# A change to a kernel

A Trainium2 kernel in raw Bass. Each change is traced through the code before it is run; then its result is given, and at the end why.

## The inputs

From the reference program:

~~~python
kernel_name = 'mk_flamingo_gated_d1_seqx_r8_79acd5'
~~~

The reference program's inputs, by name, type and shape:

~~~text
x: float32 [2, 512, 128]
ctx_1024: float32 [2, 154, 128]
g_xattn: float32 [1]
g_ffn: float32 [1]
L0_xattn_Wq: float32 [128, 128]
L0_xattn_Wk: float32 [128, 128]
L0_xattn_Wv: float32 [128, 128]
L0_xattn_Wo: float32 [128, 128]
L0_ffn_Wr: float32 [128, 8]
L0_ffn_W1: float32 [8, 128, 512]
L0_ffn_b1: float32 [8, 512]
L0_ffn_W2: float32 [8, 512, 128]
L0_ffn_b2: float32 [8, 128]
~~~

## The kernel

This version passes the check below. Parts that the changes do not touch are left out, as marked.

~~~python
from contextlib import ExitStack
import concourse.bass as bass
from concourse import mybir
F32 = mybir.dt.float32
F32R = mybir.dt.float32r
BF16 = mybir.dt.bfloat16
F16 = mybir.dt.float16
U32 = mybir.dt.uint32
ALU = mybir.AluOpType
ACT = mybir.ActivationFunctionType
AX = mybir.AxisListType
P = 128
B, S, D = 2, 512, 128
C = 154
H, HD = 16, 8
T = B * S
NT = T // P
QT = S // P
# ... lines 19 to 21 left out
E, F = 8, 512
FC = F // P
TOPK = 2
CAP = max(1, int(T * 1.25 / E))
SLOTS = TOPK * CAP
ST = -(-SLOTS // P)
STORED = E - 2
PLACES = (E * SLOTS // P + 1) * P
LAST = SLOTS - (ST - 1) * P
# ... lines 31 to 36 left out
NG = 4 * B
VW = 32
ONES_AT = (2 * HD, HD + 1)
SPLIT_FIRST = 4
ON_CHIP = 2
PICKED = 3
PRODUCTS = ((0, 0), (0, 1), (1, 0))
def groups_of_heads(qt):
    if qt == 0:
        return [(4 * n, 4, P) for n in range(4)]
    return [(0, 3, C), (3, 3, C), (6, 3, C), (9, 3, C), (12, 2, C), (14, 2, C)]
def build(nc, x, ctxT, gx, gf, wqT, wkT, wvT, woT, wr, w1, b1T, w2, b2T, out):
    with ExitStack() as stack:
        def sb(name, shape, dt=F32):
            return stack.enter_context(nc.sbuf_tensor(name, shape, dt))
        def psum(name, shape, dt=F32):
            return stack.enter_context(nc.psum_tensor(name, shape, dt))
        def sem(name):
# ... lines 55 to 60 stand in the diff
        WK, WQ = WKQ[:, 0:D], WKQ[:, D:2 * D]
        WV, WO = (sb(n, [P, D]) for n in ("WV", "WO"))
        WR = sb("WR", [P, E])
        W1 = sb("W1", [P, 2, F])
        B1 = sb("B1", [P, E, FC])
        W2 = sb("W2", [P, 2, FC, D])
        B2 = sb("B2", [P, E])
        G = sb("G", [P, 2])
        zeros = sb("zeros", [P, D])
        slot0 = sb("slot0", [P, ROW])
        identf = sb("identf", [P, P])
        identb = sb("identb", [P, P], BF16)
        identr = sb("identr", [P, P], F32R)
        head_mask = sb("head_mask", [P, 4, 4])
        block_mask = sb("block_mask", [P, 4])
        minus_raw = sb("minus_raw", [P, 4, 2])
        minus_one = sb("minus_one", [P, 1])
# ... lines 78 to 83 left out
        base = sb("base", [P, TOPK, E])
        chosen_first = sb("chosen_first", [P, ST])
# ... lines 86 to 106 left out
        late = sb("late", [P, 2 * B * H * VW + 2 * S])
        v_all = late[:, 0:2 * B * H * VW]
# ... lines 109 to 114 left out
        parts_all = sb("parts_all", [P, E * ST * ROW], F32R)
# ... lines 116 to 119 left out
        oT = late[:, 2 * B * H * VW:2 * B * H * VW + 2 * S].rearrange("p (t q) -> p t q", t=2)
# ... lines 121 to 137 left out
        onehot = sb("onehot", [P, NT, TOPK, E], BF16)
        diff = sb("diff", [P, NT])
        table_row = sb("table_row", [P, E, ST])
        share = sb("share", [P, 3, E, ST])
        slot_weight = sb("slot_weight", [P, E, ST])
        picked = sb("picked", [P, NT * TOPK, E])
        rank = sb("rank", [P, NT * TOPK])
        first = sb("first", [P, NT * TOPK])
        over = sb("over", [P, NT * TOPK])
        slot_of = sb("slot_of", [P, NT * TOPK], U32)
        xs = parts_all[:, :].bitcast(F32).rearrange("p (e n r) -> p e n r", e=E, n=ST)
        slot_f = sb("slot_f", [P, NT * TOPK])
# ... lines 150 to 153 left out
            :, :, 0:QT * SLOTS].rearrange("p e (t s) -> p e t s", t=QT)
        rows_part = top[:, :, :, :].rearrange("p t h d -> p (t h d)").rearrange("p (w t d) -> p w t d", w=2, t=NT)
        third_first = sb("third_first", [P, QT, SLOTS], F32R)
        sel_third = [third_first, *(a.rearrange("p (t s) -> p t s", t=2) for a in (
            shared[:, 2 * 2 * FC * SLOTS:(2 * 2 * FC + 2) * SLOTS], q_all[:, 2 * 2 * SLOTS:(2 * 2 + 2) * SLOTS]))]
        def sel(e, t):
            if e < ON_CHIP:
                return sel_first[:, e, t, :] if t < QT else sel_last[:, e, t - QT, :]
            return sel_third[t // QT * (1 + t % QT // 2)][:, t % (QT if t < QT else 2), :]
        xsT = q_all[:, 0:2 * 2 * SLOTS].rearrange("p (t w s) -> p t w s", t=2, w=2)
        hT = late[:, 0:2 * FC * SLOTS].rearrange("p (t c s) -> p t c s", t=2, c=FC)
        hT_part = shared[:, 0:2 * 2 * FC * SLOTS].rearrange("p (t w c s) -> p t w c s", t=2, w=2, c=FC)
        w1_part = w1_all[:, :].rearrange("p (e w f) -> p e w f", e=E, w=2)
        w2_low = sb("w2_low", [P, SPLIT_FIRST, 2, FC, D], F32R)
        w2_high = q_pack_all[:, 0:(E - SPLIT_FIRST) * 2 * FC * D].rearrange(
            "p (e w c d) -> p e w c d", e=E - SPLIT_FIRST, w=2, c=FC)
        choice_rows = xn_all[:, :].rearrange("p (k n d) -> p k n d", k=TOPK, n=NT)
# ... lines 171 to 176 stand in the diff
            return w1_all[:, 2 * F * n:2 * F * n + T] if e == STORED else w2_low[:, n].rearrange("p w c d -> p (w c d)")
        y_part = [pick(e, ST)[:, 0:2 * ST * D].rearrange("p (w n d) -> p w n d", w=2, n=ST)
                  for e in range(STORED, E)]
        SELECTED = {(0, 0): 1, (1, 0): 2, (2, 0): 3, (0, 1): 4, (1, 1): 6, (2, 1): 7}
        def gathered(e):
            return ((sc1, av)[e] if e < ON_CHIP else turn[(e + 1) % 2])[:, 0:SLOTS]
        def w1_whole(e):
            return W1[:, e % 2] if e < SPLIT_FIRST else w_late[:, e - SPLIT_FIRST, 0]
        def w2_whole(e):
            return W2[:, e % 2] if e < SPLIT_FIRST else w_late[:, e - SPLIT_FIRST, 1].rearrange(
                "p (c d) -> p c d", c=FC)
        def w2_part(e):
            return w2_low[:, e] if e < SPLIT_FIRST else w2_high[:, e - SPLIT_FIRST]
        y = p1[:, :, :].rearrange("p t (n d) -> p t n d", d=D)
        gelu_first = sb("gelu_first", [P, 1])
        yT = sb("yT", [P, 2, ST * P])
        result_of = sb("result_of", [P, E, ST], U32)
# ... lines 194 to 201 left out
        pool_step = sem("pool_step")
# ... lines 203 to 219 left out
        upto_cleared = sem("upto_cleared")
        cleared, zeroed = sem("cleared"), sem("zeroed")
        gate_ready = sem("gate_ready")
        rows_ready = sem("rows_ready")
        onehot_ready, slot_ready = sem("onehot_ready"), sem("slot_ready")
        centre_ready, router_ready, gated_ready = sem("centre_ready"), sem("router_ready"), sem("gated_ready")
        fold_ps, attn_ready, attnT_ps, attnT_ready = (
            sem(n) for n in ("fold_ps", "attn_ready", "attnT_ps", "attnT_ready"))
        x1_ps, x1_copied = sem("x1_ps"), sem("x1_copied")
        first_turned_ps, first_turned = sem("first_turned_ps"), sem("first_turned")
        diff_ready, ediff_ready = sem("diff_ready"), sem("ediff_ready")
        sent = sem("sent")
        shift_ready = sem("shift_ready")
        sel_ready, rows_high, rows_split = sem("sel_ready"), sem("rows_high"), sem("rows_split")
        xs_in = [sem(f"xs_in{e}") for e in range(E)]
        xsT_high = sem("xsT_high")
        xsT_ps, xsT_ready = sem("xsT_ps"), sem("xsT_ready")
# ... lines 237 to 242 stand in the diff
        choice_in = [[sem(f"choice_in{k}{h}") for h in range(2)] for k in range(TOPK)]
        fin_ready, stored = sem("fin_ready"), sem("stored")
# ... lines 245 to 250 stand in the diff
        FIRST_TURNED, FIRST_PLACED = 5, 6
        ROUTER = {2: "weights", 3: 0, 4: 1}
        maxima_todo = [(b, qt, *h) for b in range(B) for i in range(4) for qt in range(QT)
                       for h in groups_of_heads(qt) if h[0] // 4 == i]
        shares = (7, 8, 6, 6, 6, 5, 5, 1)
        maxima_first = maxima_todo[:shares[0]]
        FIRST_HEADS = 6
        def maxima_beside(g, n):
            todo = maxima_todo[sum(shares[:g + 1]):sum(shares[:g + 2])]
            cut = (0, 1, 2, 3, 4, 5, None) if g else (0, 1, 2, 4, 5, 6, None)
            return todo[cut[n]:cut[n + 1]]
        FOLD = (3, 5, 7)
        turns = shares[0] * ["maximum"] + [("pack", 0)]
        for g in range(NG + 1):
            turns += ["maximum" for n in (0, 1) for _ in maxima_beside(g, n)]
            turns += [("fold", FOLD.index(g))] if g in FOLD else []
            turns += ["maximum" for _ in maxima_beside(g, 2)]
# ... lines 268 to 285 left out
        def _(sp):
            sp.dma_start(X[:, 0:QT, :], x_d[:, 0:QT, :]).then_inc(x_in[0], 16)
            sp.dma_start(CT[:, :, 0:C], ctxT[:, :, 0:C]).then_inc(ctx_in, 16)
            sp.dma_start(CT[:, :, C:CP], ctxT[:, :, 0:CP - C]).then_inc(ctx_in, 16)
            sp.dma_start(X[:, QT:NT, :], x_d[:, QT:NT, :]).then_inc(x_in[1], 16)
            sp.dma_start(WV[:, :], wvT).then_inc(wv_in, 16)
            sp.wait_ge(zero_ready, 1)
            sp.dma_start(slots.rearrange("(p n) r -> p n r", p=P),
                         slot0[:, :].unsqueeze(1).to_broadcast([P, PLACES // P, ROW])).then_inc(laid, 16)
            def clear_table(g):
                sp.dma_start(res_d[:, g], zeros[:, :].unsqueeze(1).to_broadcast([P, NT, D])).then_inc(laid, 16)
            for g in range(TOPK):
                clear_table(g)
            sp.dma_start(G[:, 0:1], gx.partition_broadcast(P)).then_inc(small_in, 16)
            sp.dma_start(G[:, 1:2], gf.partition_broadcast(P)).then_inc(small_in, 16)
            sp.dma_start(WR[:, :], wr).then_inc(small_in, 16)
            sp.dma_start(B1[:, :, :], b1T).then_inc(small_in, 16)
# ... lines 303 to 308 stand in the diff
                    sp.wait_ge(pv_done, NG - 1)
                if e == SPLIT_FIRST + 2:
                    sp.wait_ge(pv_done, NG)
                sp.dma_start(w1_whole(e), w1[e]).then_inc(w_in[e], 16)
                sp.dma_start(w2_whole(e), w2[e].rearrange("(c p) d -> p c d", p=P)).then_inc(w_in[e], 16)
            sp.wait_ge(sent, 16 * NT * TOPK)
            sp.wait_ge(xsT_ps, ON_CHIP)
            for e in (PICKED, *range(PICKED), *range(PICKED + 1, E)):
                r = slice(0, ROW) if e >= PICKED else slice(D, ROW)
# ... lines 318 to 328 stand in the diff
        @block.gpsimd
        def _(pool):
            steps = [0]
            def step(ins):
                steps[0] += 1
                ins.then_inc(pool_step, 1)
                pool.wait_ge(pool_step, steps[0])
            pool.memset(zeros[:, :], 0.0)
            step(pool.memset(slot0[:, :], 0.0))
            step(pool.memset(slot0[:, D:D + 1], FAR))
            pool.memset(half[:, :], -0.5).then_inc(zero_ready, 1)
            pool.memset(identf[:, :], 0.0)
            step(pool.memset(head_mask[:, :, :], 1.0))
            step(pool.affine_select(out=identf[:, :], in_=identf[:, :], compare_op=ALU.not_equal, fill=1.0,
                                    base=0, pattern=[[-1, P]], channel_multiplier=1))
            step(pool.affine_select(out=head_mask[:, :, :], in_=head_mask[:, :, :], compare_op=ALU.is_ge,
                                    fill=0.0, base=0, pattern=[[-HD, 4], [-32, 4]], channel_multiplier=1))
# ... lines 346 to 358 left out
            def root(tiles, n):
                pool.wait_ge(var_ready, n)
                nc.gpsimd.tensor_tensor(rstd[:, slice(*tiles)], mean_var[:, slice(*tiles), 1],
                                        half[:, slice(*tiles)], ALU.pow).then_inc(rstd_ready, 1)
# ... lines 363 to 373 left out
            for b in range(B):
                pool.tensor_copy(CT[:, b, CP:P + 4 * 32].rearrange("p (j k) -> p j k", k=32),
                                 CT[:, b, P:CP].unsqueeze(1).to_broadcast([P, 3, 32])).then_inc(ctx_rep, 1)
            def keys_for_max(b, h0):
                pool.tensor_tensor(kTr[:, b, h0:H],
                                   kT_part[:, 0, b, 0:C].unsqueeze(1).to_broadcast([P, H - h0, C]),
                                   head_mask[:, :, :].rearrange("p i j -> p (i j)")[:, h0:H].unsqueeze(2)
                                   .to_broadcast([P, H - h0, C]), ALU.mult).then_inc(kTr_ready, 1)
# ... lines 382 to 402 left out
            for b in range(B):
                pool.tensor_tensor(k1[:, b], k_pack[:, :, b, P:CP].unsqueeze(2).to_broadcast([P, 4, 4, 32]),
                                   block_mask[:, :].unsqueeze(1).unsqueeze(3).to_broadcast([P, 4, 4, 32]),
                                   ALU.mult).then_inc(k_ready, 1)
            pool.memset(upto[:, :], 1.0).then_inc(upto_cleared, 1)
            keys_for_max(1, 0)
            pool.wait_ge(upto_cleared, 1)
            pool.affine_select(out=upto[:, :], in_=upto[:, :], compare_op=ALU.is_ge, fill=0.0,
                               base=0, pattern=[[1, P]], channel_multiplier=-1)
            pool.iota(expert_no[:, :], pattern=[[1, E]], base=0, channel_multiplier=0,
                      allow_small_or_imprecise_dtypes=True)
            pool.iota(base[:, :, :], pattern=[[CAP, TOPK], [SLOTS, E]], base=-1, channel_multiplier=0,
                      allow_small_or_imprecise_dtypes=True)
            pool.iota(place_no[:, :, :], pattern=[[SLOTS, PICKED], [1, SLOTS]], base=0, channel_multiplier=0,
                      allow_small_or_imprecise_dtypes=True)
            pool.memset(rows[:, :, D:ROW], 0.0)
            pool.memset(chosen_first[:, 0:1], 1.0)
            step(pool.memset(chosen_first[:, 1:ST], 0.0))
# ... lines 421 to 426 stand in the diff
            def split_weights(n):
                e = n // 2
                pool.wait_ge(w_in[e], 32)
                w, part = ((w1_whole(e), w1_part[:, e]), (w2_whole(e), w2_part(e)))[n % 2]
                step(pool.tensor_copy(part[:, 0], w))
                last = pool.tensor_tensor(part[:, 1], w, part[:, 0], ALU.subtract)
                if n % 2:
                    last.then_inc(w_split, 1)
            def later_keys(g):
                pool.wait_ge(sc_free, 3 * g + 2)
                m = p0[:, g % 2, :, 0:P]
                pool.affine_select(out=m, in_=m, compare_op=ALU.is_ge, fill=0.0, base=0,
                                   pattern=[[0, 4], [1, P]], channel_multiplier=-1).then_inc(masked, 1)
            def send(k, t, choices=range(TOPK)):
                pool.wait_ge(slot_ready, k + 1)
                pool.wait_ge(ediff_ready, k + 1)
                pool.wait_ge(rows_ready, 1 if k == 0 else 2 + t - QT)
                for c in (TOPK * t + n for n in choices):
                    nc.gpsimd.indirect_dma_start(
                        out=slots, out_offset=bass.IndirectOffsetOnAxis(ap=slot_of[:, c:c + 1], axis=0),
                        in_=rows[:, t, :], in_offset=None,
                        bounds_check=E * SLOTS - 1, oob_is_err=False).then_inc(sent, 16)
# ... lines 449 to 451 left out
                later_keys(g)
                if g < SPLIT_FIRST:
                    split_weights(2 * g)
                    split_weights(2 * g + 1)
                if g == SPLIT_FIRST:
                    pool.wait_ge(pool_step, steps[0])
                    pool.iota(token_row, pattern=[[1, NT], [NT, P]], base=0, channel_multiplier=0,
                              allow_small_or_imprecise_dtypes=True).then_inc(token_ready, 1)
            pool.wait_ge(laid, 16 * (1 + TOPK))
            pool.wait_ge(consts3, 2)
            for t in range(QT - 1):
                send(0, t)
            send(0, QT - 1, range(TOPK - 1))
            root(blocks[1], 4)
            send(0, QT - 1, range(TOPK - 1, TOPK))
            for t in range(QT, NT):
                send(1, t)
# ... lines 469 to 480 stand in the diff
            act.dma_start(WQ[:, :], wqT).then_inc(wq_in, 16)
            def clear(dst, n):
                return act.activation(dst, zeros[:, :].unsqueeze(1).to_broadcast([P, n, D]), ACT.Copy)
            act.wait_ge(zero_ready, 1)
            clear(v_all[:, :], 2 * B * H * VW // D).then_inc(zeroed, 1)
            clear(top[:, :, :, :].rearrange("p t h d -> p (t h d)"), QT * H * 4 * HD // D).then_inc(zeroed, 1)
            act.wait_ge(kv_ps, 1)
            act.activation(kT[:, :, :], sc1[:, 0:B * CP], ACT.Copy).then_inc(kT_ready, 1)
            def turned_rows(b):
                act.wait_ge(xnT_ps, b + 1)
                act.activation(xnT[:, b, :], sc[:, b, :], ACT.Copy).then_inc(xnT_ready, 1)
            def high_queries(b):
                act.wait_ge(q_ps, b + 1)
                act.activation(qT[:, 0, b, :], (sc[:, 2, :], sc1[:, :])[b], ACT.Copy).then_inc(q_high, 1)
            turned_rows(0)
            high_queries(0)
            act.wait_ge(minus_ready, 1)
# ... lines 498 to 501 left out
            def place_values():
                act.wait_ge(kv_ps, 2)
                act.wait_ge(zeroed, 1)
                act.activation(v0[:, :, :, 0:HD],
                               av[:, 0:B * D].rearrange("p (b h d) -> p b h d", b=B, h=H),
                               ACT.Copy).then_inc(v_ready, 1)
                for j in range(4):
                    q = slice(32 * j, 32 * j + C1)
                    last_keys = av[q, B * D:2 * B * D].rearrange("p (b j i d) -> p b j i d", b=B, j=4, i=4)
                    act.activation(v1[q, :, :, j, 0:HD], last_keys[:, :, j], ACT.Copy).then_inc(v_ready, 1)
# ... lines 512 to 514 left out
            def pack(g):
                act.wait_ge(q_packed_ps, g + 1)
                act.activation(q_pack[:, g % 4, g // 4, :], turn[turns.index(("pack", g)) % 2][:, :],
                               ACT.Copy).then_inc(q_packed, 1)
# ... lines 519 to 522 left out
            def high_weights(e):
                act.wait_ge(w_in[e], 32)
                act.activation(w1_part[:, e, 0], w1_whole(e), ACT.Copy)
                act.activation(w2_part(e)[:, 0], w2_whole(e), ACT.Copy).then_inc(w_high, 1)
            def copy_values(pair):
# ... lines 528 to 530 left out
                pieces = 1 if pair < NG // 2 - 1 else 2
                for n in range(pieces):
                    q = slice(S // pieces * n, S // pieces * (n + 1))
                    act.activation(oT[:, pair % 2, q], av[:, q], ACT.Copy).then_inc(oT_ready, 1)
            def exp_of_difference(k):
                tiles = slice(*blocks[k])
# ... lines 537 to 539 left out
            for g in range(NG):
# ... lines 541 to 543 left out
                for pair in range(2):
                    heads = slice(2 * pair, 2 * pair + 2)
# ... lines 546 to 550 left out
                if g == FIRST_TURNED:
                    act.wait_ge(first_turned_ps, 1)
                    act.activation(attnT, turn[turns.index(("turned", 0)) % 2][:, :], ACT.Copy).then_inc(first_turned, 1)
# ... lines 554 to 559 left out
            def copy_attention(h):
                q = slice(2 * P * h, 2 * P * (h + 1))
                act.wait_ge(attnT_ps, h + 1)
                act.activation(attnT[:, q], TURNED[h][:, q], ACT.Copy).then_inc(attnT_ready, 1)
# ... lines 564 to 568 left out
            def high_of_rows(t0, t1):
                tiles = slice(t0, t1)
                act.wait_ge(rows_ready, 1 + max(0, t1 - QT))
                act.activation(rows_part[:, 0, tiles, :], rows[:, tiles, 0:D], ACT.Copy).then_inc(rows_high, 1)
            def keep_residual(h):
                act.wait_ge(x1_ps, h + 1)
                act.activation(x1[:, slice(*HALVES[h]), :], sc[:, 1 + h, 0:2 * (D + E)].rearrange(
                    "p (t c) -> p t c", t=2)[:, :, 0:D], ACT.Copy).then_inc(x1_copied, 1)
# ... lines 577 to 586 left out
            def high_rows(e):
# ... lines 588 to 590 left out
                act.activation(xsT[:, e % 2, 0, :], gathered(e), ACT.Copy).then_inc(xsT_high, 1)
# ... lines 592 to 599 left out
            def hidden(e):
                if e >= 2:
                    act.wait_ge(h_split, 2 * e - 2)
                for c in range(FC):
# ... lines 604 to 606 left out
                    if e >= ON_CHIP and c == 1:
                        act.wait_ge(h_ready, FC * e + 2)
                        act.wait_ge(yT_ps, e - 1)
                        act.activation(hT_part[:, e % 2, 0, 0:2, 0:SLOTS], hT[:, e % 2, 0:2, :],
                                       ACT.Copy).then_inc(h_high, 1)
            for e in range(ON_CHIP):
                high_rows(e)
                if e == 0:
                    for h in range(2):
                        keep_residual(h)
                hidden(e)
                high_weights(SPLIT_FIRST + 2 + e)
            add_bias(0)
            high_rows(ON_CHIP)
            add_bias(1)
            for e in range(ON_CHIP, E):
                if e + 1 < E:
                    high_rows(e + 1)
# ... lines 625 to 638 stand in the diff
            occupied = [None, None]
            def bank(reader=None):
                n = uses[0] % 2
                uses[0] += 1
                if occupied[n]:
                    pe.wait_ge(*occupied[n])
                if reader is None:
                    full[0] += 1
                    reader = (turn_free, full[0])
                occupied[n] = reader
                return turn[n]
            def fill(ps, n):
                for _ in range(n):
                    pe.matmul(ps, identb[:, :], mask_q[:, :, :].rearrange("p h k -> p (h k)"), start=True, stop=True,
                              skip_group_check=True)
            pe.wait_ge(zero_ready, 1)
            for n in (4, 4, 2):
                pe.matmul(sc[:, 3, 0:n * P].rearrange("p (n d) -> p n d", n=n), zeros[:, :],
                          zeros[:, :].unsqueeze(1).to_broadcast([P, n, P]), start=True, stop=True,
# ... lines 658 to 717 left out
            def scores(g):
# ... lines 719 to 722 left out
                for j in range(4):
                    q = slice(32 * j, 32 * j + 32)
# ... lines 725 to 774 left out
            def count(k):
# ... lines 776 to 779 left out
                w = TOPK * E
                behind = range(tiles[0])
                for u in behind:
                    pe.matmul(ps[:, 0:len(tiles) * w].rearrange("p (t c) -> p t c", c=w), ones[:, :],
                              onehot[:, u].rearrange("p k e -> p (k e)").unsqueeze(1)
                              .to_broadcast([P, len(tiles), w]), start=(u == 0), stop=False,
                              skip_group_check=True)
                pe.wait_ge(onehot_ready, k + 1)
                mm = pe.matmul(ps[:, 0:len(tiles) * w], upto[:, :],
                               onehot[:, slice(*blocks[k])].rearrange("p t k e -> p (t k e)"),
                               start=not behind, stop=False, skip_group_check=True)
                for c, u in zip(here, tiles[:-1]):
                    later = len(tiles) - 1 - c
                    mm = pe.matmul(ps[:, (c + 1) * w:len(tiles) * w].rearrange("p (t c) -> p t c", c=w),
                                   ones[:, :], onehot[:, u].rearrange("p k e -> p (k e)").unsqueeze(1)
                                   .to_broadcast([P, later, w]), start=False, stop=True,
# ... lines 796 to 917 left out
            def add_rows(h):
                tiles = slice(*HALVES[h])
# ... lines 920 to 958 left out
            def gather(e):
# ... lines 960 to 965 left out
                for n in range(ST):
                    m = P if n < ST - 1 else LAST
# ... lines 968 to 988 left out
            def down(e, chunks=range(FC)):
                ps = (sc1, av)[e % 2][:, 0:SLOTS]
                if e >= 2:
                    pe.wait_ge(y_ready, e - 1)
                for c in chunks:
                    if c % 2 == 0:
                        pe.wait_ge(h_split, 2 * e + c // 2 + 1)
# ... lines 996 to 1000 left out
            def turn_results(e):
                pe.wait_ge(yT_ready, e + 1)
                pe.wait_ge(padded, 1)
                for n in range(ST):
                    mm = pe.transpose((sc1, av)[e % 2][:, n * P:n * P + P], yT[:, e % 2, n * P:n * P + P],
                                      identf[:, :])
                mm.then_inc(y_ps, 1)
            gather_first()
            fill(sc[:, 3, :], 4)
            up(0)
            gather_on_chip(1, 1)
            down(0, range(FC // 2))
            up(1)
            down(0, range(FC // 2, FC))
            turn_results(0)
            gather_on_chip(2, 1)
            down(1)
            for e in range(ON_CHIP, E):
                if ON_CHIP < e < E - 1:
                    gather(e + 1)
# ... lines 1021 to 1036 stand in the diff
                pe.wait_ge(sum_copied, h + 1)
                for n in range(QT):
                    mm = pe.transpose(sc[:, h, n * P:n * P + P], sumT[:, h, n * P:n * P + P], identf[:, :])
# ... lines 1040 to 1047 stand in the diff
            for h in range(2):
                turn_sums(h)
        @block.vector
        def _(dve):
            steps, uses, banks, norms = [0], [0], [0], [0]
            def step(ins):
                steps[0] += 1
                ins.then_inc(vec_step, 1)
                dve.wait_ge(vec_step, steps[0])
            def bank():
                uses[0] += 1
                dve.wait_ge(turn_full, uses[0])
                banks[0] += 1
                return turn[(banks[0] - 1) % 2]
            def pass_bank():
                banks[0] += 1
            def statistics(tiles, src):
# ... lines 1065 to 1070 left out
                v = mean_var[:, slice(*tiles), 1]
                dve.tensor_scalar(v, v, EPS, None, ALU.add).then_inc(var_ready, 1)
# ... lines 1073 to 1085 left out
            def normalise(pair):
                ps = bank()[:, :].rearrange("p (n d) -> p n d", d=VW)
                step(dve.reciprocal(inv[:, pair], ps[:, :, 2 * HD:2 * HD + 2]))
                dve.tensor_tensor(attn[:, :, pair % 2].rearrange("p t (j r d) -> p t j r d", j=4, r=2),
                                  ps[:, :, 0:2 * HD].rearrange("p (t j) (r d) -> p t j r d", t=QT, r=2),
                                  inv[:, pair].rearrange("p (t j) r -> p t j r", t=QT).unsqueeze(4)
                                  .to_broadcast([P, QT, 4, 2, HD]),
                                  ALU.mult).then_inc(turn_free, 1)
            def router(part):
# ... lines 1095 to 1098 left out
                else:
                    tiles = slice(QT * part, QT * part + QT)
                    if part == 0:
                        dve.tensor_copy(WOR[:, :], ps[:, QT * E:QT * E + E])
                    dve.tensor_tensor(given[:, tiles, :], ps[:, 0:QT * E].rearrange("p (t e) -> p t e", e=E),
                                      std[:, tiles].unsqueeze(2).to_broadcast([P, QT, E]),
# ... lines 1105 to 1107 left out
            def add_first(h):
                tiles = slice(2 * h, 2 * h + 2)
                ps = bank()[:, 0:2 * (D + E)].rearrange("p (t c) -> p t c", t=2)
                dve.tensor_tensor(x1[:, tiles, :], ps[:, :, 0:D], X[:, tiles, :], ALU.add)
                dve.tensor_tensor(logits[:, tiles, :], ps[:, :, D:D + E], given[:, tiles, :],
                                  ALU.add).then_inc(turn_free, 1)
# ... lines 1114 to 1122 left out
            def mark(k):
# ... lines 1124 to 1126 left out
                dve.tensor_tensor(onehot[:, t0:t1],
                                  expert_no[:, :].unsqueeze(1).unsqueeze(2).to_broadcast([P, n, TOPK, E]),
                                  best_at[:, t0:t1, 0:TOPK].unsqueeze(3).to_broadcast([P, n, TOPK, E]),
                                  ALU.is_equal).then_inc(onehot_ready, 1)
                dve.tensor_tensor(diff[:, t0:t1], best[:, t0:t1, 1], best[:, t0:t1, 0], ALU.subtract)
            def places_of_experts(k):
                t0, t1 = blocks[k]
                n = t1 - t0
                cols = slice(TOPK * t0, TOPK * t1)
                dve.wait_ge(onehot_ready, k + 1)
                step(dve.tensor_tensor(picked[:, cols, :].rearrange("p (t k) e -> p t (k e)", k=TOPK),
                                       onehot[:, t0:t1].rearrange("p t k e -> p t (k e)"),
                                       base[:, :, :].rearrange("p k e -> p (k e)").unsqueeze(1)
                                       .to_broadcast([P, n, TOPK * E]), ALU.mult))
                step(dve.tensor_reduce(first[:, cols], picked[:, cols, :], AX.X, ALU.add))
# ... lines 1142 to 1146 left out
            def normalise_half(h):
                n = slice(8 * h, 8 * h + 8)
# ... lines 1149 to 1151 left out
                dve.tensor_tensor(attn[:, 2 * h:2 * h + 2, 1].rearrange("p t (j r d) -> p t j r d", j=4, r=2),
                                  ps[:, :, 0:2 * HD].rearrange("p (t j) (r d) -> p t j r d", t=2, r=2),
                                  inv[:, 3, n].rearrange("p (t j) r -> p t j r", t=2).unsqueeze(4)
                                  .to_broadcast([P, 2, 4, 2, HD]),
                                  ALU.mult).then_inc(attn_ready, 1)
            def choose_last():
# ... lines 1158 to 1168 left out
                v = mean_var[:, slice(*blocks[1]), 1]
                dve.tensor_scalar(v, v, EPS, None, ALU.add).then_inc(var_ready, 1)
# ... lines 1171 to 1175 left out
            def select_rows(k, e, first=0, last_one=QT, done=True):
# ... lines 1177 to 1179 left out
                shape = [P, t1 - t0, TOPK, CAP]
# ... lines 1181 to 1184 left out
                last = dve.tensor_tensor(part.rearrange("p t (c s) -> p t c s", c=TOPK),
                                         place_no[:, e, :].rearrange("p (c s) -> p c s", c=TOPK).unsqueeze(1)
                                         .to_broadcast(shape),
                                         slot_f[:, TOPK * t0:TOPK * t1].rearrange("p (t c) -> p t c", c=TOPK)
                                         .unsqueeze(3).to_broadcast(shape), ALU.is_equal)
                if done:
                    last.then_inc(sel_ready, 1)
            def low_of_rows(n, t0, t1):
                tiles = slice(t0, t1)
# ... lines 1194 to 1196 left out
            def scale_difference(k):
                tiles = slice(*blocks[k])
                dve.tensor_tensor(diff[:, tiles], diff[:, tiles], rstd[:, tiles], ALU.mult).then_inc(diff_ready, 1)
            def place(k):
                t0, t1 = blocks[k]
                cols = slice(TOPK * t0, TOPK * t1)
                ps = bank()
                dve.tensor_tensor(picked[:, cols, :],
                                  ps[:, 0:(t1 - t0) * TOPK * E].rearrange("p (c e) -> p c e", e=E),
# ... lines 1206 to 1208 left out
                step(dve.tensor_reduce(rank[:, cols], picked[:, cols, :], AX.X, ALU.add))
                dve.tensor_scalar(over[:, cols], rank[:, cols], float(CAP), FAR, ALU.is_gt, ALU.mult)
                step(dve.tensor_tensor(first[:, cols], first[:, cols], rank[:, cols], ALU.add))
                dve.tensor_tensor(slot_f[:, cols], first[:, cols], over[:, cols], ALU.add)
                dve.tensor_tensor(slot_of[:, cols], first[:, cols], over[:, cols],
                                  ALU.add).then_inc(slot_ready, 1)
# ... lines 1215 to 1222 left out
            dve.tensor_reduce(minus_one[:, :], minus_raw[:, :, :], AX.XY, ALU.add).then_inc(minus_ready, 1)
# ... lines 1224 to 1226 left out
            dve.tensor_tensor(kTr[:, 0, 0:FIRST_HEADS],
                              kT_part[:, 0, 0, 0:C].unsqueeze(1).to_broadcast([P, FIRST_HEADS, C]),
                              head_mask[:, :, :].rearrange("p i j -> p (i j)")[:, 0:FIRST_HEADS].unsqueeze(2)
                              .to_broadcast([P, FIRST_HEADS, C]), ALU.mult).then_inc(kTr_first, 1)
# ... lines 1231 to 1240 left out
            def last_later_keys():
                g = NG - 1
                for pair in range(2):
                    heads = slice(2 * pair, 2 * pair + 2)
                    m = p0[:, g % 2, heads, 0:P]
                    dve.wait_ge(sc_free, 3 * g + pair + 1)
                    last = dve.scalar_tensor_tensor(m, m, FINITE, upto[:, :].unsqueeze(1).to_broadcast([P, 2, P]),
                                                    ALU.min, ALU.mult)
                last.then_inc(last_masked, 1)
            for g in range(NG + 1):
# ... lines 1251 to 1277 left out
                if g == 1:
                    dve.wait_ge(rstd_ready, 2)
                    dve.tensor_tensor(std[:, :], mean_var[:, :, 1], rstd[:, :], ALU.mult)
                    dve.tensor_scalar(centre[:, :], identf[:, :], -1.0 / D, None, ALU.add).then_inc(centre_ready, 1)
# ... lines 1282 to 1294 left out
            last_tiles = slice(*blocks[1])
# ... lines 1296 to 1302 left out
            def results_and_weights(batch):
# ... lines 1304 to 1306 left out
                in_row = [P, batch.stop - batch.start, ST]
                dve.tensor_tensor(result_of[:, batch, :], xs[:, batch, :, D], table_row[:, batch, :],
                                  ALU.add).then_inc(index_ready, 1)
                dve.tensor_scalar(share[:, 0, batch, :], second, 1.0, None, ALU.add)
                step(dve.tensor_tensor(share[:, 1, batch, :], second,
                                       chosen_first[:, :].unsqueeze(1).to_broadcast(in_row), ALU.max))
# ... lines 1313 to 1319 left out
            def results_out(e):
                dve.wait_ge(y_ps, e + 1)
                dve.wait_ge(weights_ready, 1 if e <= ON_CHIP else 2)
                if 2 <= e < STORED:
                    dve.wait_ge(back[e % 2], 16 * ST * (e // 2))
                dve.tensor_tensor(y[:, e % 2, :, :] if e < STORED else y_last[:, e - STORED], (sc1, av)[e % 2][:, 0:ST * D]
                                  .rearrange("p (n d) -> p n d", d=D),
                                  slot_weight[:, e, :].unsqueeze(2).to_broadcast([P, ST, D]),
                                  ALU.mult).then_inc(y_ready, 1)
            def split_hidden(e, chunks=range(0, FC, 2)):
# ... lines 1330 to 1332 left out
                for c in chunks:
                    dve.wait_ge(h_ready, FC * e + c + 2)
                    h = hT[:, t, c:c + 2, :]
                    if e >= ON_CHIP and c == 0:
                        dve.wait_ge(h_high, e - ON_CHIP + 1)
                    else:
                        step(dve.tensor_copy(hT_part[:, t, 0, c:c + 2, 0:SLOTS], h))
                    dve.tensor_tensor(hT_part[:, t, 1, c:c + 2, 0:SLOTS], h, hT_part[:, t, 0, c:c + 2, 0:SLOTS],
                                      ALU.subtract).then_inc(h_split, 1)
            dve.memset(yT[:, :, SLOTS:ST * P], 0.0).then_inc(padded, 1)
            def low_weights(e):
                dve.wait_ge(w_high, e - SPLIT_FIRST + 1)
                dve.tensor_tensor(w1_part[:, e, 1], w1_whole(e), w1_part[:, e, 0], ALU.subtract)
                dve.tensor_tensor(w2_part(e)[:, 1], w2_whole(e), w2_part(e)[:, 0],
                                  ALU.subtract).then_inc(w_late_split, 1)
            def mark_tokens(e, n):
                dve.wait_ge(token_ready, 1)
                dve.tensor_scalar(pick(e, n)[:, :], token_row[:, :], xs[:, e, n, D:D + 1], None,
# ... lines 1351 to 1358 stand in the diff
            select_rows(1, 1, 2, QT)
            split_hidden(0, (0,))
            low_rows(1)
            split_hidden(0, (2,))
            select_rows(1, 2, 0, 2, False)
            select_rows(1, 2, 2, QT)
            split_hidden(1)
            low_rows(2)
            low_weights(SPLIT_FIRST)
            results_and_weights(slice(0, 3))
            results_out(0)
            results_out(1)
            low_rows(3)
            split_hidden(2)
            low_weights(SPLIT_FIRST + 1)
            low_rows(4)
            split_hidden(3)
            low_weights(SPLIT_FIRST + 2)
            low_rows(5)
            results_out(2)
            results_and_weights(slice(3, E))
            split_hidden(4)
            low_rows(6)
            results_out(3)
            low_weights(SPLIT_FIRST + 3)
            split_hidden(5)
            results_out(4)
            low_rows(7)
            mark_tokens(6, 0)
            mark_tokens(6, 1)
            split_hidden(6)
            results_out(5)
            mark_tokens(6, 2)
            split_hidden(7)
# ... lines 1393 to 1407 stand in the diff
                h, at = divmod(n * c, QT)
                dve.wait_ge(sum_turned, h + 1)
                dve.tensor_tensor(fin[:, tiles, :], fin[:, tiles, :], sc[:, h, at * P:(at + n) * P].rearrange(
                    "p (n d) -> p n d", n=n), ALU.add).then_inc(fin_ready, 1)
def kernel(x, ctx_1024, g_xattn, g_ffn, L0_xattn_Wq, L0_xattn_Wk, L0_xattn_Wv, L0_xattn_Wo,
           L0_ffn_Wr, L0_ffn_W1, L0_ffn_b1, L0_ffn_W2, L0_ffn_b2):
    import numpy as np
    from concourse import bacc
    from concourse.bass_utils import run_bass_kernel_spmd
    woT = np.transpose(np.reshape(L0_xattn_Wo, (D, 4, 2, 2, HD)), (2, 1, 3, 4, 0)).reshape(D, D)
    arrays = {
        "x": np.reshape(x, (T, D)),
        "ctxT": np.transpose(ctx_1024, (2, 0, 1)),
        "gx": g_xattn,
        "gf": g_ffn,
        "wqT": np.transpose(L0_xattn_Wq),
        "wkT": np.transpose(L0_xattn_Wk),
# ... lines 1425 to 1434 left out
    for name, a in arrays.items():
        arrays[name] = a = np.ascontiguousarray(a)
        args.append(nc.dram_tensor(name, a.shape, mybir.dt.from_np(a.dtype), kind="ExternalInput").ap())
    out = nc.dram_tensor("out", (T, D), F32, kind="ExternalOutput").ap()
    build(nc, *args, out)
    done = run_bass_kernel_spmd(nc, [arrays], core_ids=[0])
    return done.results[0]["out"].reshape(B, S, D)
~~~

## The check

Each version is built for the chip and then run in the instruction-level simulator with its race detector on. The run must end, and the outputs must be finite and agree with the reference within bounds. A version can fail by a data race, a semaphore race, a deadlock, NaN or inf, wrong values, a read of memory that it has not written, or a refusal by the build. The simulator fills memory that was never written with NaN and refuses most reads of bytes that still belong to an earlier tile.

## Change 1, to the kernel above

~~~diff
--- before.py
+++ after.py
@@ -55,6 +55,7 @@
             return stack.enter_context(nc.semaphore(name))
         slots = nc.dram_tensor("slots", (PLACES, ROW), F32, kind="Internal").ap()
         results = nc.dram_tensor("results", (TOPK * T, D), F32, kind="Internal").ap()
+        last_results = nc.dram_tensor("last_results", (T, D), F32, kind="Internal").ap()
         X = sb("X", [P, NT, D])
         CT = sb("CT", [P, B, P + 4 * 32])
         WKQ = sb("WKQ", [P, 2 * D])
@@ -171,6 +172,7 @@
         token_row = W1[:, :, :].rearrange("p n f -> p (n f)")
         y_last = W2[:, :, :, :].rearrange("p n c d -> p (n c d)")[:, 0:2 * ST * D].rearrange(
             "p (e n d) -> p e n d", e=2, n=ST)
+        last_rows = late[:, 2 * QT * P:2 * QT * P + NT * D].rearrange("p (n d) -> p n d", n=NT)
         sumT = late[:, 0:2 * QT * P].rearrange("p (h q) -> p h q", h=2)
         fin = X
         def pick(e, n):
@@ -237,6 +239,9 @@
         h_ps, h_ready, h_split, h_high = sem("h_ps"), sem("h_ready"), sem("h_split"), sem("h_high")
         yT_ps, yT_ready, y_ps, y_ready = sem("yT_ps"), sem("yT_ready"), sem("y_ps"), sem("y_ready")
         back = [sem(f"back{n}") for n in range(2)]
+        last_back, last_laid, choices_added = sem("last_back"), sem("last_laid"), sem("choices_added")
+        last_in = [sem(f"last_in{h}") for h in range(2)]
+        y_high = sem("y_high")
         token_ready, pick_ready, y_split = sem("token_ready"), sem("pick_ready"), sem("y_split")
         sum_ps, sum_copied, sum_turned = sem("sum_ps"), sem("sum_copied"), sem("sum_turned")
         padded, weights_ready, index_ready = sem("padded"), sem("weights_ready"), sem("index_ready")
@@ -245,6 +250,7 @@
         x_d = x.rearrange("(n p) d -> p n d", p=P)
         out_d = out.rearrange("(n p) d -> p n d", p=P)
         res_d = results.rearrange("(g p n) d -> p g n d", g=TOPK, p=P)
+        last_d = last_results.rearrange("(p n) d -> p n d", p=P)
         NPIECES = 4
         blocks = ((0, QT), (QT, NT))
         HALVES = ((QT, QT + 2), (QT + 2, NT))
@@ -303,6 +309,8 @@
             sp.dma_start(WO[:, :], woT).then_inc(wo_in, 16)
             sp.dma_start(B2[:, :], b2T).then_inc(wo_in, 16)
             for e in range(E):
+                if e == 2:
+                    sp.dma_start(last_d, zeros[:, :].unsqueeze(1).to_broadcast([P, NT, D])).then_inc(last_laid, 16)
                 if 2 <= e < SPLIT_FIRST:
                     sp.wait_ge(w_split, e - 1)
                 if e == SPLIT_FIRST:
@@ -318,11 +326,16 @@
                 sp.dma_start(xs[:, e, :, r], slots[e * SLOTS:e * SLOTS + ST * P, r].rearrange(
                     "(n p) r -> p n r", p=P)).then_inc(xs_in[e], 16)
             for n in range(2):
-                sp.wait_ge(back[n], 16 * ST * STORED // 2)
-            for k in range(TOPK):
-                sp.dma_start(choice_rows[:, k, 0:QT], res_d[:, k, 0:QT]).then_inc(choice_in[k][0], 16)
+                sp.wait_ge(back[n], 16 * ST * (STORED // 2 - n))
+            for h in range(2):
+                for k in range(TOPK):
+                    tiles = slice(QT * h, QT * h + QT)
+                    sp.dma_start(choice_rows[:, k, tiles], res_d[:, k, tiles]).then_inc(choice_in[k][h], 16)
+            sp.wait_ge(h_split, 2 * E)
+            sp.wait_ge(last_back, 16 * ST)
+            sp.dma_start(last_rows[:, 0:QT], last_d[:, 0:QT]).then_inc(last_in[0], 16)
             n = NT // NPIECES
-            for c in range(NPIECES):
+            for c in range(0, NPIECES, 2):
                 sp.wait_ge(fin_ready, c + 1)
                 sp.dma_start(out_d[:, n * c:n * c + n, :], fin[:, n * c:n * c + n, :]).then_inc(stored, 16)
             sp.wait_ge(stored, 16 * NPIECES)
@@ -421,6 +434,7 @@
             step(pool.memset(chosen_first[0:CAP - P, 1:2], 1.0))
             pool.memset(table_row[:, :, 0:1], 0.0)
             step(pool.memset(table_row[:, :, 1:ST], float(T)))
+            pool.memset(table_row[:, STORED - 1, :], 0.0)
             step(pool.memset(table_row[0:CAP - P, :, 1:2], 0.0))
             pool.iota(rows[:, :, D], pattern=[[1, NT]], base=0, channel_multiplier=NT,
                       allow_small_or_imprecise_dtypes=True).then_inc(consts3, 1)
@@ -469,12 +483,21 @@
             for e in range(STORED):
                 pool.wait_ge(index_ready, 1 if e <= ON_CHIP else 2)
                 pool.wait_ge(y_ready, e + 1)
+                table, places, landed = (results, TOPK * T, back[e % 2]) if e < STORED - 1 else (last_results, T, last_back)
+                if e == STORED - 1:
+                    pool.wait_ge(last_laid, 16)
                 for n in range(ST):
                     m = P if n < ST - 1 else LAST
                     nc.gpsimd.indirect_dma_start(
-                        out=results, out_offset=bass.IndirectOffsetOnAxis(ap=result_of[0:m, e, n:n + 1], axis=0),
+                        out=table, out_offset=bass.IndirectOffsetOnAxis(ap=result_of[0:m, e, n:n + 1], axis=0),
                         in_=y[0:m, e % 2, n, :], in_offset=None,
-                        bounds_check=TOPK * T - 1, oob_is_err=False).then_inc(back[e % 2], 16)
+                        bounds_check=places - 1, oob_is_err=False).then_inc(landed, 16)
+            for h in range(2):
+                tiles = slice(QT * h, QT * h + QT)
+                for k in range(TOPK):
+                    pool.wait_ge(choice_in[k][h], 16)
+                pool.tensor_tensor(choice_rows[:, 0, tiles], choice_rows[:, 0, tiles], choice_rows[:, 1, tiles],
+                                   ALU.add).then_inc(choices_added, 1)
         @block.scalar
         def _(act):
             act.dma_start(WK[:, :], wkT).then_inc(wk_in, 16)
@@ -625,14 +648,22 @@
                 hidden(e)
                 if e > ON_CHIP:
                     add_bias(e - 1)
+            def high_results(e):
+                act.wait_ge(y_ready, e + 1)
+                act.activation(y_part[e - STORED][:, 0], y_last[:, e - STORED], ACT.Copy).then_inc(y_high, 1)
+            high_results(E - 2)
             add_bias(E - 1)
-            for n in range(2):
-                act.wait_ge(back[n], 16 * ST * STORED // 2)
-            for k in range(TOPK):
-                act.dma_start(choice_rows[:, k, QT:NT], res_d[:, k, QT:NT]).then_inc(choice_in[k][1], 16)
+            high_results(E - 1)
+            act.wait_ge(h_split, 2 * E)
+            act.wait_ge(last_back, 16 * ST)
+            act.dma_start(last_rows[:, QT:NT], last_d[:, QT:NT]).then_inc(last_in[1], 16)
             for h in range(2):
                 act.wait_ge(sum_ps, h + 1)
                 act.activation(sumT[:, h, :], turn[h][:, :], ACT.Copy).then_inc(sum_copied, 1)
+            n = NT // NPIECES
+            for c in range(1, NPIECES, 2):
+                act.wait_ge(fin_ready, c + 1)
+                act.dma_start(out_d[:, n * c:n * c + n, :], fin[:, n * c:n * c + n, :]).then_inc(stored, 16)
         @block.tensor
         def _(pe):
             uses, full = [0], [0]
@@ -1021,16 +1052,16 @@
                 up(e, 1 if e == ON_CHIP else e - 2 if e >= ON_CHIP + 2 else None, PICKED if e == ON_CHIP else None)
                 if e > ON_CHIP:
                     down(e - 1)
-            def pick_results(e, h):
+            def pick_results(e, h, pieces=range(ST)):
                 pe.wait_ge(y_split, e - STORED + 1)
-                for n in range(ST):
+                for n in pieces:
                     pe.wait_ge(pick_ready, ST * (e - STORED) + n + 1)
                     for part in range(2):
                         mm = pe.matmul(turn[h][:, :], y_part[e - STORED][:, part, n, :],
                                        pick(e, n)[:, h * QT * P:(h + 1) * QT * P],
                                        start=(e == STORED and n == part == 0),
                                        stop=(e == E - 1 and n == ST - 1 and part == 1), skip_group_check=True)
-                if e == E - 1:
+                if e == E - 1 and pieces[-1] == ST - 1:
                     mm.then_inc(sum_ps, 1)
             def turn_sums(h):
                 pe.wait_ge(h_ready, FC * E)
@@ -1040,8 +1071,9 @@
                 mm.then_inc(sum_turned, 1)
             turn_results(E - 2)
             down(E - 1)
-            pick_results(E - 2, 0)
+            pick_results(E - 2, 0, range(1))
             turn_results(E - 1)
+            pick_results(E - 2, 0, range(1, ST))
             pick_results(E - 2, 1)
             for h in range(2):
                 pick_results(E - 1, h)
@@ -1351,8 +1383,7 @@
                                   ALU.is_equal).then_inc(pick_ready, 1)
             def split_results(e):
                 i = e - STORED
-                dve.wait_ge(y_ready, e + 1)
-                step(dve.tensor_copy(y_part[i][:, 0], y_last[:, i]))
+                dve.wait_ge(y_high, i + 1)
                 dve.tensor_tensor(y_part[i][:, 1], y_last[:, i], y_part[i][:, 0], ALU.subtract).then_inc(y_split, 1)
             select_rows(1, 1, 0, 2, False)
             low_rows(0)
@@ -1393,15 +1424,18 @@
             results_out(6)
             split_results(6)
             mark_tokens(7, 0)
+            results_out(7)
             mark_tokens(7, 1)
+            split_results(7)
             mark_tokens(7, 2)
-            results_out(7)
-            split_results(7)
             for h in range(2):
                 tiles = slice(QT * h, QT * h + QT)
-                for k in range(TOPK):
-                    dve.wait_ge(choice_in[k][h], 16)
-                    step(dve.tensor_tensor(fin[:, tiles, :], fin[:, tiles, :], choice_rows[:, k, tiles], ALU.add))
+                dve.wait_ge(choices_added, h + 1)
+                step(dve.tensor_tensor(fin[:, tiles, :], fin[:, tiles, :], choice_rows[:, 0, tiles], ALU.add))
+            for h in range(2):
+                tiles = slice(QT * h, QT * h + QT)
+                dve.wait_ge(last_in[h], 16)
+                step(dve.tensor_tensor(fin[:, tiles, :], fin[:, tiles, :], last_rows[:, tiles], ALU.add))
             n = NT // NPIECES
             for c in range(NPIECES):
                 tiles = slice(n * c, n * c + n)
~~~

### Trace

1. Inventory, in diff order. The constants are T=1024, NT=8, QT=4, CAP=160, SLOTS=320, ST=3, LAST=64 and STORED=6.
- A DRAM table `last_results` (1024×128) is added.
- `last_rows` is a view of `late[:, 1024:2048]`.
- There are six new semaphores: `last_back`, `last_laid`, `choices_added`, two `last_in`, and `y_high`. `last_d` is a view.
- SP clears `last_d` at e == 2, waits on new `back` counts, loads every `choice_rows`, loads half of `last_rows`, and stores pieces 0 and 2.
- Pool gains a memset of `table_row[:, 5, :]`, sends expert 5 to the new table, and adds the two choices.
- ACT gains `high_results`, half of `last_rows`, and stores 1 and 3.
- PE splits `pick_results(6, 0)` around `turn_results(7)`.
- DVE drops its high copy, reorders the tail, and adds `choice_rows[:, 0]` and then `last_rows`.

2. Counts on `back`. Experts 0, 2 and 4 each add 3×16 to `back[0]`, giving 144. Experts 1 and 3 give `back[1]` 96. SP waits for `16 * ST * (STORED // 2 - n)`, which is 144 and 96. Expert 5 puts 48 on `last_back`, and both readers wait for `16 * ST` = 48. DVE `results_out(5)` waits for `back[1]` at 48×2 = 96, from experts 1 and 3. All three counts agree with the increments.

3. Is the new table complete and correctly indexed? SP zeroes all of `last_d`, and Pool waits for `last_laid` at 16 before expert 5. Zeros are ready because SP waited on `zero_ready`. A token takes expert 5 at most once among its two choices, so indices do not repeat. The token number is `iota pattern=[[1, NT]] ... channel_multiplier=NT`, that is 8p+t, which matches `"(p n) d -> p n d"`. The bound becomes 1023 and the offset row for expert 5 is all zero, so second choices also land in 0..1023. Empty slots carry FAR, whose value is not printed; it already had to exceed the larger bound. The values are right.

4. The memsets that make that offset row, in Pool order:
- `pool.memset(table_row[:, :, 0:1], 0.0)`
- `step(pool.memset(table_row[:, :, 1:ST], float(T)))`
- `pool.memset(table_row[:, STORED - 1, :], 0.0)`, which is new and unstepped
- `step(pool.memset(table_row[0:CAP - P, :, 1:2], 0.0))`

The first two are finished before the new one: the step waits for the second memset, and the first is ahead of it on the same queue. The new one writes partitions 0..127, expert 5, columns 0..2. The next writes partitions 0..31, all experts, column 1. Both therefore write `table_row[0:32, 5, 1]`. Does anything order them? The new memset has no `then_inc`, and no `pool.wait_ge` stands between the two. The step's wait comes after the second write has been issued.

5. Does queue order close it? The Trainium skill's GPSIMD page says an instruction's completion gates only what waits on its semaphore and does not hold back the next Pool instruction. It also says each core starts the next instruction after its own share, and these bytes belong to the same cores. On silicon the writes would probably land in order, and both are 0.0. A detector that asks for a semaphore between overlapping writes would still report it. The surrounding code treats that as needed. `step(pool.memset(slot0[:, :], 0.0))` precedes the overlapping `slot0[:, D:D + 1]`. `chosen_first[:, 1:ST]` is stepped before `chosen_first[0:CAP - P, 1:2]`, while its disjoint neighbour is not. ACT even waits on its own `zeroed` before `v0`. This is an open write-after-write pair.

6. `last_rows` against `hT`. `hT` covers `late[:, 0:2560]`, so columns 1024..2047 hit both halves of it. Both loaders wait for `h_split` at 16. That is two increments for each of eight experts, and each follows DVE's read of `hT`. ACT's own high copy is covered because DVE waits for `h_high` before that subtract. `sumT` stops at column 1024. The definition of `w_late` is left out, but `hT` already occupied these columns. The region is free when the loads start.

7. `high_results`. ACT waits for `y_ready` 7 and 8, and reads `y_last` written by DVE. It writes `y_part`, in the fourth blocks of `w1_all` and `w2_low`, whose PE readers (experts up to 3) are behind `y_ps` 7. DVE's `dve.wait_ge(y_high, i + 1)` then orders the subtract. The removed `y_ready` wait is implied by ACT's, so the handover holds.

8. Is there a cycle in the tail?
- DVE `results_out(6)` needs `y_ps` 7, from `turn_results(6)`, which needs only `add_bias(6)`. ACT's loop reaches that before `high_results(6)`.
- DVE `split_results(6)` then gets `y_high` 1.
- PE `pick_results(6, 0, range(1))` needs `y_split` 1 and `pick_ready` 1, both issued earlier by DVE.
- `turn_results(7)` needs `add_bias(7)`, which follows `high_results(6)`.
- `results_out(7)` comes before `mark_tokens(7, 1)`, while PE's next pieces concern expert 6, already marked.
- `high_results(7)` gets `y_ready` 8, and `split_results(7)` follows.

No cycle is found.

9. PSUM. The split pick keeps accumulating in `turn[0]`. `turn_results(7)` writes `av` between the pieces, a separate tensor, and only the first matmul has `start`. `sum_ps` fires only for e == 7 with `pieces[-1]` = 2, so once per h. The groups stay intact.

10. Final adds. Pool waits for both `choice_in[k][h]`, adds SBUF to SBUF (legal for that engine) and signals `choices_added`. DVE waits for h+1. Both `last_in` waits precede the second loop, and each `fin` update is stepped. SP stores after `fin_ready` 1 and 3, ACT after 2 and 4; `stored` reaches 64, which SP awaits. Moving the second-half loads from ACT to SP keeps the `back` waits.

11. Weighing. Arithmetic, tables, tail order and overlays all hold. The one open place is the new unstepped memset of `table_row[:, STORED - 1, :]` followed by an overlapping memset on Pool. Both store 0.0, so values cannot show it; only the race detector can. The forecast is a data race there, tempered by the chance that same-engine in-order writes are accepted.

Verdict before the run: it fails with a data race (chance of passing: 42 in 100).

### Result

The version failed with a data race.

~~~text
RaceCondition: Single-core race (core 0)
WRITE(table_row) without proper synchronization with prior op WRITE(table_row) which is Pool instruction #65, but this WRITE is only synchronized with Pool instructions through #64.
Prior Instruction I-236 :  PL Memset wait:S[pool_step]>=29 out=[dt.float32@table_row_set+15:[[24, 128], [1, 3]]] mode=Const constant=0 
Current Instruction I-237 :  PL Memset out=[dt.float32@table_row_set+1:[[24, 32], [3, 8]]] mode=Const constant=0  update:S[pool_step]++1
~~~

## Trying a fix

Step 4 found this pair: I-236 is the new memset of `table_row[:, STORED - 1, :]`, Pool instruction #65, and I-237 is the memset of `table_row[0:CAP - P, :, 1:2]`, synchronized only through #64. A repair must put a `pool_step` wait between them; `step` does that.

~~~diff
--- before.py
+++ after.py
@@ -435,5 +435,5 @@
             pool.memset(table_row[:, :, 0:1], 0.0)
             step(pool.memset(table_row[:, :, 1:ST], float(T)))
-            pool.memset(table_row[:, STORED - 1, :], 0.0)
+            step(pool.memset(table_row[:, STORED - 1, :], 0.0))
             step(pool.memset(table_row[0:CAP - P, :, 1:2], 0.0))
             pool.iota(rows[:, :, D], pattern=[[1, NT]], base=0, channel_multiplier=NT,
~~~

With `step`, the new memset increments `pool_step` and Pool waits for that count before the overlapping memset is issued. The helper counts its own steps, and the printed `pool_step` wait uses `steps[0]`, so no count should shift. The remaining risk is a second fault in the changed tail that the early stop hid: the `last_rows` loads over `late`, the `y_part` overlay written by ACT, or the stores. The trace's steps 6 to 10 found none there, though some of those lines are left out. Chance of passing: 77 in 100.

The patched version passed the check.

The pass confirms that the added wait orders the pair and that the check reports nothing further in the changed tail; the patched version was not run on a chip. The patch cures the fault and keeps the change whole. The try's "must put a `pool_step` wait" is too strong: a wait on another semaphore that the first memset increments would order them too.

## Why change 1 failed

The message reports two overlapping Pool writes with no semaphore wait behind the earlier one; the wait at `pool_step` 29 covers Pool instructions only through #64. Before the change, the stepped memset to `float(T)` stood directly ahead of the narrower one. On the chip the same cores write the shared bytes, and both memsets store 0.0, so either order leaves the same bytes, and the wait changes no result there: this follows from the GPSIMD page's core map (not run).

The trace in hindsight. The forecast was right. Step 4 decided it, by finding that both memsets write `table_row[0:32, 5, 1]` with no wait between. The run settles step 5's doubt: the checker does not accept Pool queue order for overlapping writes.

False details elsewhere:
- Step 8 says `turn_results(6)` "needs only `add_bias(6)`"; it also waits `pe.wait_ge(padded, 1)`, met by an early DVE memset.
- Step 10 says "Both `last_in` waits precede the second loop"; each is inside it, before its own add.
- Step 10's "each `fin` update is stepped" fails for the last adds, which carry `then_inc(fin_ready, 1)`.

Step 3 infers the size of FAR, which is not printed; step 8 rests on `add_bias`, left out. The patched version passed, which fits steps 6 to 9 in finding no other fault.

To carry over. When a memset is inserted into a Pool sequence that uses `step`, compare its bytes with the reads and writes of that tensor before and after it that no wait separates from it; where two overlap, this checker wants a semaphore wait or an explicit drain between them, even where both write the same value.
